# A change to a kernel

A Trainium2 kernel in raw Bass. Each change is traced through the code before it is run; then its result is given, and at the end why.

## The inputs

From the reference program:

~~~python
kernel_name = 'mk_adaln_attn_ffn_d2_seqx_r4_dc7b98'
~~~

The reference program's inputs, by name, type and shape:

~~~text
x: float32 [2, 1024, 256]
condB_tauraws: float32 [2]
cond_256: float32 [2, 64]
condB_bn2: float32 [2]
cond_1024: float32 [2, 256]
itok_B_0_2: int32 [2]
condB_zX: float32 [2]
condB_zY: float32 [2]
condB_zR: float32 [2]
itok_B_0_7: int32 [2]
L0_cond_tau_ctx: float32 []
L0_cond_Wg: float32 [256, 512]
L0_cond_bg: float32 [256]
L0_cond_Wn1: float32 [64, 256]
L0_cond_bn1: float32 [64]
L0_cond_Wsoma: float32 [256, 256]
L0_cond_bsoma: float32 [256]
L0_cond_Wtemp: float32 [256, 256]
L0_cond_btemp: float32 [256]
L0_cond_Wout: float32 [256, 256]
L0_cond_gamma: float32 [256]
L0_cond_beta: float32 [256]
L0_attn_ln1_w: float32 [256]
L0_attn_ln1_b: float32 [256]
L0_attn_in_proj_w: float32 [1160, 256]
L0_attn_conv_w: float32 [640, 4]
L0_attn_conv_b: float32 [640]
L0_attn_dt_bias: float32 [8]
L0_attn_A_log: float32 [8]
L0_attn_D: float32 [8]
L0_attn_norm_w: float32 [512]
L0_attn_out_proj_w: float32 [256, 512]
L0_attn_ln2_w: float32 [256]
L0_attn_ln2_b: float32 [256]
L0_attn_mlp_w1: float32 [1024, 256]
L0_attn_mlp_b1: float32 [1024]
L0_attn_mlp_w2: float32 [256, 1024]
L0_attn_mlp_b2: float32 [256]
L0_cond2_W1: float32 [256, 64]
L0_cond2_b1: float32 [64]
L0_cond2_v: float32 [64]
L0_ffn_keys: float32 [16, 256]
L0_ffn_w1: float32 [16, 1024, 256]
L0_ffn_b1: float32 [16, 1024]
L0_ffn_w2: float32 [16, 256, 1024]
L0_ffn_b2: float32 [16, 256]
L0_ffn_rw: float32 [16, 256]
L0_ffn_rb: float32 [16]
L1_attn_Wq: float32 [256, 256]
L1_attn_Wk: float32 [256, 256]
L1_attn_Wv: float32 [256, 256]
L1_attn_Wo: float32 [256, 256]
L1_attn_lambda_q1: float32 [32]
L1_attn_lambda_k1: float32 [32]
L1_attn_lambda_q2: float32 [32]
L1_attn_lambda_k2: float32 [32]
L1_attn_gamma: float32 [64]
L1_cond2_weight: float32 [8, 256, 256]
L1_cond2_bias: float32 [8, 256]
L1_ffn_wg: float32 [256, 8]
L1_ffn_w1: float32 [8, 256, 1024]
L1_ffn_b1: float32 [8, 1024]
L1_ffn_w2: float32 [8, 1024, 256]
L1_ffn_b2: float32 [8, 256]
~~~

## The kernel

This version passes the check below. Parts that the changes do not touch are left out, as marked.

~~~python
from contextlib import ExitStack
import numpy as np
import concourse.bass as bass
from concourse import mybir
F32 = mybir.dt.float32
I32 = mybir.dt.int32
U32 = mybir.dt.uint32
BF16 = mybir.dt.bfloat16
F32R = mybir.dt.float32r
ALU = mybir.AluOpType
ACT = mybir.ActivationFunctionType
AX = mybir.AxisListType
B, T, E = 2, 1024, 256
N = B * T
P = 128
NT = N // P
# ... lines 17 to 34 left out
ROWS = [("tau", 3), ("bn2", 2), ("gamma", 256), ("beta", 256), ("dtb", 8), ("alog", 8), ("dskip", 8),
        ("mlpb2", 256), ("rb", 16), ("zx", 2), ("zy", 2), ("zr", 2), ("lam", 128)]
# ... lines 37 to 39 left out
    at, out = 0, {}
# ... lines 41 to 51 left out
        at, n = CONST_AT[name]
# ... lines 53 to 80 left out
        def sb(name, shape, dt=F32):
            return ctx.enter_context(nc.sbuf_tensor(name, shape, dt))
# ... lines 83 to 294 left out
    def then(ins):
        count[0] += 1
        ins.then_inc(sem, 1)
        eng.wait_ge(sem, count[0])
# ... lines 299 to 337 left out
        def sb(name, shape, dt=F32):
            return ctx.enter_context(nc.sbuf_tensor(name, shape, dt))
# ... lines 340 to 438 left out
    Z, XT, BC, SEG, YD, YO, S = 0, 1, 2, 3, 5, 6, 7
    with ExitStack() as ctx:
        def sb(name, shape, dt=F32):
            return ctx.enter_context(nc.sbuf_tensor(name, shape, dt))
# ... lines 443 to 644 left out
        def sb(name, shape, dt=F32):
            return ctx.enter_context(nc.sbuf_tensor(name, shape, dt))
# ... lines 647 to 798 left out
        def sb(name, shape, dt=F32):
            return ctx.enter_context(nc.sbuf_tensor(name, shape, dt))
# ... lines 801 to 809 left out
        it = sb("it", [P, B], I32)
# ... lines 811 to 943 left out
NB = N // JOB
TOP = 3.0e38
def route_phase(nc, k):
    ps = k.ps
    KK, LG, LGT, TR, CNT = 0, 1, 2, (3, 4, 5, 6), 0
    BO = (7, 1, 2)
    with ExitStack() as ctx:
        def sb(name, shape, dt=F32):
            return ctx.enter_context(nc.sbuf_tensor(name, shape, dt))
# ... lines 953 to 972 left out
        one = sb("one", [1, 4])
# ... lines 974 to 1028 left out
        def _(sp):
            sp.wait_ge(k.r_sel, 1)
            load_first_mixture(sp, k, sp.value_load(k.first[0:1, 0:1], min_val=0, max_val=E0 - 1), 0)
# ... lines 1032 to 1043 left out
        def _(dve):
# ... lines 1045 to 1079 left out
            sums = ps[0:1, CNT, 0:NT * E0].rearrange("p (e b t) -> p e b t", e=E0, b=NB)
            then(nc.vector.tensor_reduce(a[:, :, :], sums, AX.X, ALU.add))
# ... lines 1082 to 1095 left out
            nc.vector.tensor_copy(k.first[:, :], sn[:, 0, 0:1]).then_inc(k.r_sel, 1)
# ... lines 1097 to 1137 left out
        last = nc.tensor.matmul(out, lhs[a], rhs[b], start=(start and n == 0), stop=(stop and n == 2), **kw)
# ... lines 1139 to 1148 left out
        def sb(name, shape, dt=F32):
            return ctx.enter_context(nc.sbuf_tensor(name, shape, dt))
# ... lines 1151 to 1284 left out
def laplace_phase(nc, k):
    ps = k.ps
    with ExitStack() as ctx:
        def sb(name, shape, dt=F32):
            return ctx.enter_context(nc.sbuf_tensor(name, shape, dt))
# ... lines 1290 to 1347 left out
                    nc.scalar.activation(k.qh[:, f, w * W:(w + 1) * W], ps[:, bank(w, f), :], ACT.Copy,
                                         scale=SCALE).then_inc(k.l_q, 1)
            keys(0)
            for w in range(1, NW):
                keys(w)
                queries(w - 1)
            queries(NW - 1)
        @block.gpsimd
        def _(pool):
            for b in range(B):
                y = k.hT[:, :, b * T:(b + 1) * T]
                s = nb[:, :, b * T:(b + 1) * T]
                nc.gpsimd.tensor_tensor(s[:, :, 1:T - 1], y[:, :, 0:T - 2], y[:, :, 2:T], ALU.add).then_inc(k.l_nb, 1)
                for at, of in ((0, 1), (T - 1, T - 2)):
                    nc.gpsimd.tensor_tensor(s[:, :, at:at + 1], y[:, :, of:of + 1], y[:, :, of:of + 1],
                                            ALU.add).then_inc(k.l_nb, 1)
            nc.gpsimd.memset(k.qz[:, :, :, :, :].bitcast(F32), 0.0).then_inc(k.l_zero, 1)
            pool.wait_ge(k.l_zero, 1)
            pool.wait_ge(k.l_ql, EB)
            for i in range(QZ):
                place_queries(nc, k, i)
        @block.vector
        def _(dve):
            then = chain(k, dve, "dve")
            def derivative(w):
                b, tok = w // 2, slice(w * W, (w + 1) * W)
                for f in range(EB):
                    y, o = k.hT[:, f, tok], du[:, f, tok]
                    then(nc.vector.tensor_scalar(o, y, z[:, 0, b:b + 1], z[:, 1, b:b + 1], ALU.mult, ALU.add))
                    then(nc.vector.tensor_tensor(o, o, y, ALU.mult))
                    dve.wait_ge(k.l_nb, 3 * (b + 1))
                    then(nc.vector.scalar_tensor_tensor(o, nb[:, f, tok], k.row("zy", b), o, ALU.mult, ALU.add))
                    dve.wait_ge(k.l_mm, EB * w + f + 1)
                    nc.vector.scalar_tensor_tensor(o, ps[:, bank(w, f), :], k.row("zx", b), o, ALU.mult,
                                                   ALU.add).then_inc(k.l_du, 1)
            def low_keys(w):
                for f in range(EB):
                    dve.wait_ge(k.l_k, EB * w + f + 1)
                    tok = slice(w * W, (w + 1) * W)
                    nc.vector.tensor_tensor(k.kl[:, f, tok], ps[:, bank(w, f), :], k.kh[:, f, tok],
                                            ALU.subtract).then_inc(k.l_kl, 1)
            def low_queries(w):
                tok = slice(w * W, (w + 1) * W)
                for f in range(EB):
                    dve.wait_ge(k.l_q, EB * w + f + 1)
                    nc.vector.scalar_tensor_tensor(k.ql[:, f, tok], ps[:, bank(w, f), :], SCALE, k.qh[:, f, tok],
                                                   ALU.mult, ALU.subtract).then_inc(k.l_ql, 1)
            then(nc.vector.tensor_scalar(z[:, 0, :], k.row("zr", 0, B), -1.0, None, ALU.mult))
            then(nc.vector.scalar_tensor_tensor(z[:, 1, :], k.row("zy", 0, B), -2.0, k.row("zr", 0, B), ALU.mult,
                                                ALU.add))
            derivative(0)
            derivative(1)
            low_keys(0)
            for w in range(2, NW):
                derivative(w)
                low_keys(w - 1)
                low_queries(w - 2)
            low_keys(NW - 1)
            low_queries(NW - 2)
            low_queries(NW - 1)
            for i in range(NT):
                dve.wait_ge(k.l_vm, i + 1)
                nc.vector.tensor_copy(k.v[:, i, :], ps[:, i % 8, 0:E]).then_inc(k.l_v, 1)
QZ = 3
def place_queries(nc, k, i):
    for n, part in enumerate((k.qh, k.ql)):
        for s in range(4):
            r = slice(32 * s, 32 * s + 32)
            last = nc.gpsimd.tensor_copy(k.qz[r, i % QZ, n, :, s, :], part[r, :, i * P:(i + 1) * P])
    last.then_inc(k.a_qz, 1)
HEADS = 4
UNITS = NT * HEADS
def attention_phase(nc, k):
    ps = k.ps
    TR, PV = 4, 6
    with ExitStack() as ctx:
        def sb(name, shape, dt=F32):
            return ctx.enter_context(nc.sbuf_tensor(name, shape, dt))
        pr = sb("pr", [P, 3, 2, T])
        dT = k.hT[:, :, 0:T].rearrange("p q (j t) -> p q j t", t=P)
# ... lines 1428 to 1433 stand in the diff
        maskb = sb("maskb", [P, P], BF16)
        lam = sb("lamt", [P, 68])
        block = ctx.enter_context(nc.Block())
        def unit(n):
            i, h = n // HEADS, n % HEADS
            return i, i % TB, h
        def groups(n):
            c = unit(n)[1]
            return [range(g, min(g + 4, c + 1)) for g in range(0, c + 1, 4)]
        at, first = 0, []
        for n in range(UNITS):
            first.append(at)
            at += len(groups(n))
        first.append(at)
        def half(n, u, wide):
            if unit(n)[1] < 4:
                return ps[:, 2 * u + n % 2, 0:wide]
            return ps[:, 2 * u:2 * u + 2, :].rearrange("p b t -> p (b t)")[:, 0:wide]
        @block.tensor
        def _(pe):
            def scores(n, u):
                i, c, h = unit(n)
                keys = (i - c) * P
                before = n - 1 if c >= 4 or (n and unit(n - 1)[1] >= 4) else n - 2
                if before >= 0:
                    pe.wait_ge(k.a_exp, 2 * before + u + 1)
                s = 2 * h + u
                f = s // 4
                qs = [k.qz[:, i % QZ, part, f, s % 4, :] for part in range(2)]
                wide = (c + 1) * P
                out = half(n, u, wide)
                if s == 0:
                    pe.wait_ge(k.a_qz, i + 1)
                for at in range(0, wide, W):
                    to = min(at + W, wide)
                    product3(nc, out[:, at:to], qs, [x[:, f, keys + at:keys + to] for x in (k.kh, k.kl)], True,
                             to < wide, skip_group_check=True)
# ... lines 1471 to 1477 stand in the diff
                    for j in blks:
                        last = nc.tensor.transpose(ps[:, TR + (first[n] + g) % 2, (j % 4) * P:(j % 4 + 1) * P],
                                                   pr[:, n % 3, 0, j * P:(j + 1) * P], k.const("ident"))
                    last.then_inc(k.a_tr, 1)
            def product(n):
                i, c, h = unit(n)
                if h == 0 and i >= 2:
                    pe.wait_ge(k.a_att, i - 1)
                for g, blks in enumerate(groups(n)):
                    pe.wait_ge(k.a_ev, first[n] + g + 1)
                    for j in blks:
                        last = nc.tensor.matmul(ps[:, PV + i % 2, h * 64:(h + 1) * 64], dT[:, n % 2, j, :],
                                                k.v[:, i - c + j, h * 64:(h + 1) * 64], start=(h == 0 and j == 0),
                                                stop=(j == c), skip_group_check=True)
                last.then_inc(k.a_pv, 1)
            pe.wait_ge(k.a_mask, 2)
            for n in range(UNITS + 2):
                if n >= 2:
                    turn(n - 2)
                if n < UNITS:
                    scores(n, 0)
                    scores(n, 1)
                if n >= 2:
# ... lines 1501 to 1509 stand in the diff
            nc.scalar.activation(lam[:, 64:66], lam[:, 64:66], ACT.Exp).then_inc(k.a_lexp, 1)
            def turn(n):
                for g, blks in enumerate(groups(n)):
                    act.wait_ge(k.a_tr, first[n] + g + 1)
                    if n >= 2 and g == 0:
                        act.wait_ge(k.a_pv, n - 1)
                    nc.scalar.copy(dT[:, n % 2, blks[0]:blks[-1] + 1, :],
                                   ps[:, TR + (first[n] + g) % 2, 0:len(blks) * P].rearrange("p (j t) -> p j t", t=P)
                                   ).then_inc(k.a_ev, 1)
            def exponentials(n, u):
                wide = (unit(n)[1] + 1) * P
                act.wait_ge(k.a_max, 2 * n + u + 1)
                if n >= 3 and u == 0:
                    act.wait_ge(k.a_tr, first[n - 2])
                nc.scalar.activation(pr[:, n % 3, u, 0:wide], half(n, u, wide), ACT.Exp, bias=nmax[:, n % 2, u:u + 1],
                                     accum_out=sums[:, u, n:n + 1]).then_inc(k.a_exp, 1)
            for n in range(UNITS + 2):
                if n >= 2:
                    turn(n - 2)
                if n < UNITS:
                    exponentials(n, 0)
                    exponentials(n, 1)
        @block.vector
        def _(dve):
            then = chain(k, dve, "dve")
            nc.vector.tensor_copy(identb[:, :], k.const("ident")).then_inc(k.a_mask, 1)
            nc.vector.tensor_copy(maskb[:, :], k.const("causal")).then_inc(k.a_mask, 1)
            l = k.row("lam", 0, 128).rearrange("p (a q d) -> p a q d", a=2, q=2)
            then(nc.vector.tensor_tensor(lam[:, 0:64].rearrange("p (a d) -> p a d", a=2), l[:, :, 0, :], l[:, :, 1, :],
                                         ALU.mult))
            nc.vector.tensor_reduce(lam[:, 64:66], lam[:, 0:64].rearrange("p (a d) -> p a d", a=2), AX.X,
                                    ALU.add).then_inc(k.a_lam, 1)
            dve.wait_ge(k.a_lexp, 1)
            then(nc.vector.tensor_tensor(lam[:, 66:67], lam[:, 65:66], lam[:, 64:65], ALU.subtract))
            then(nc.vector.tensor_scalar(lam[:, 67:68], lam[:, 66:67], -LAMBDA_INIT, None, ALU.add))
            def largest(n, u):
                wide = (unit(n)[1] + 1) * P
                dve.wait_ge(k.a_qk, 2 * n + u + 1)
                if n >= 2:
                    dve.wait_ge(k.a_exp, 2 * n - 3 + u)
                nc.vector.tensor_reduce(nmax[:, n % 2, u:u + 1], half(n, u, wide), AX.X, ALU.max,
                                        negate=True).then_inc(k.a_max, 1)
            def difference(n):
# ... lines 1553 to 1561 stand in the diff
                then(nc.vector.reciprocal(rc[:, :], sums[:, 0, HEADS * i:HEADS * (i + 1)]))
                heads = k.att[:, i, :].rearrange("p (h d) -> p h d", h=HEADS)
                nc.vector.tensor_tensor(heads, ps[:, PV + i % 2, 0:E].rearrange("p (h d) -> p h d", h=HEADS),
                                        rc[:, :].unsqueeze(2).to_broadcast([P, HEADS, 64]),
                                        ALU.mult).then_inc(k.a_att, 1)
                dve.wait_ge(k.a_att, i + 1)
                then(nc.vector.tensor_tensor(sq[:, :], k.att[:, i, :], k.att[:, i, :], ALU.mult))
                then(nc.vector.tensor_reduce(k.ms[:, i, :], sq[:, :].rearrange("p (h d) -> p h d", h=HEADS), AX.X,
                                             ALU.add))
            for n in range(UNITS):
                if n:
                    difference(n - 1)
                largest(n, 0)
                largest(n, 1)
                if n % HEADS == 2 and n > 2:
# ... lines 1577 to 1583 stand in the diff
        def _(act):
            nc.scalar.activation(k.ms[:, :, :], k.ms[:, :, :], ACT.Sqrt, bias=k.eps[:, 0:1],
                                 scale=1.0 / 64).then_inc(k.n_sd, 1)
        @block.vector
        def _(dve):
            then = chain(k, dve, "dve")
            dve.wait_ge(k.n_sd, 1)
            then(nc.vector.reciprocal(k.ms[:, :, :], k.ms[:, :, :]))
            then(nc.vector.tensor_scalar(k.ms[:, :, :], k.ms[:, :, :], 1.0 - LAMBDA_INIT, None, ALU.mult))
            heads = k.att[:, :, :].rearrange("p i (h d) -> p (i h) d", h=HEADS)
            scale = k.ms[:, :, :].rearrange("p i h -> p (i h)").unsqueeze(2).to_broadcast([P, NT * HEADS, 64])
            half = NT * HEADS // 2
            nc.vector.tensor_tensor(heads[:, 0:half], heads[:, 0:half], scale[:, 0:half], ALU.mult).then_inc(k.n_1, 1)
        @block.gpsimd
        def _(pool):
            pool.wait_ge(k.n_1, 1)
            heads = k.att[:, :, :].rearrange("p i (h d) -> p (i h) d", h=HEADS)
            scale = k.ms[:, :, :].rearrange("p i h -> p (i h)").unsqueeze(2).to_broadcast([P, NT * HEADS, 64])
            half = NT * HEADS // 2
            nc.gpsimd.tensor_tensor(heads[:, half:], heads[:, half:], scale[:, half:], ALU.mult)
def attention_out_phase(nc, k):
    with nc.Block() as block:
        @block.tensor
        def _(pe):
            for i in range(NT):
                if i >= 8:
                    pe.wait_ge(k.n_x, i - 7)
                for j in range(EB):
                    last = nc.tensor.matmul(k.ps[:, i % 8, 0:E], k.hT[:, j, i * P:(i + 1) * P], k.wo[:, j, :],
                                            start=(j == 0), stop=(j == EB - 1))
                last.then_inc(k.n_mm, 1)
        @block.vector
        def _(dve):
            for i in range(NT):
                dve.wait_ge(k.n_mm, i + 1)
                nc.vector.tensor_tensor(k.X[:, i, 0:E], k.X[:, i, 0:E], k.ps[:, i % 8, 0:E],
                                        ALU.add).then_inc(k.n_x, 1)
SLOTS = E1 * CAP
ST = SLOTS // P
OUTSIDE = 1.0e5
PIECES = 8
def subject_phase(nc, k):
    ps = k.ps
    with ExitStack() as ctx:
        def sb(name, shape, dt=F32):
            return ctx.enter_context(nc.sbuf_tensor(name, shape, dt))
        it = sb("it1", [1, B], I32)
        ws = sb("ws", [P, B, EB, E])
        bs = sb("bs", [P, B, EB])
        wgt = sb("wgt", [P, EB, E1])
        zero = sb("zero", [P, E])
        cT = sb("cT", [P, EB, N])
        lg = sb("lg1", [P, NT, E1])
        v8 = sb("v81", [P, NT, 8])
        i8 = sb("i81", [P, NT, 8], U32)
        ix = sb("ix", [P, NT])
        oh = sb("oh1", [P, NT, E1])
        base = sb("base1", [P, NT, E1])
        tot = sb("tot1", [P, NT, E1])
        keep = sb("keep", [P, NT])
        slot = sb("slot", [P, NT])
        tmp = sb("tmp1", [P, NT])
        LG, CUM = 0, 1
        block = ctx.enter_context(nc.Block())
        @block.sync
        def _(sp):
            sp.dma_start(it[:, :], k.d["itok1"].unsqueeze(0)).then_inc(k.s_it1, 16)
            sp.dma_start(wgt[:, :, :], k.d["wgt"]).then_inc(k.s_wgt, 16)
            sp.wait_ge(k.s_it1, 16)
            for b in range(B):
                s = sp.value_load(it[0:1, b:b + 1], min_val=0, max_val=NSUB - 1)
                sp.dma_start(ws[:, b, :, :], k.d["subw"][bass.ds(s, 1)].squeeze(0)).then_inc(k.s_ws[b], 16)
                sp.dma_start(bs[:, b, :], k.d["subb"][bass.ds(s, 1)].squeeze(0)).then_inc(k.s_ws[b], 16)
            sp.wait_ge(k.u_zero, 1)
            sp.dma_start(k.xs.rearrange("(p q) e -> p q e", p=P),
                         zero[:, :].unsqueeze(1).to_broadcast([P, ST, E])).then_inc(k.s_xz, 16)
            sp.wait_ge(k.s_xz, 16)
        @block.tensor
        def _(pe):
            for b in range(B):
# ... lines 1664 to 1704 left out
        def _(dve):
            then = chain(k, dve, "dve")
            nc.vector.memset(zero[:, :], 0.0).then_inc(k.u_zero, 1)
            wide = [P, NT, E1]
# ... lines 1709 to 1716 left out
            nc.vector.tensor_tensor(lg[:, :, :], lg[:, :, :], v8[:, :, 0:1].to_broadcast(wide),
                                    ALU.subtract).then_inc(k.u_sub, 1)
            then(nc.vector.tensor_copy(ix[:, :], i8[:, :, 0]))
            nc.vector.tensor_tensor(oh[:, :, :], k.const("iota", 0, E1).unsqueeze(1).to_broadcast(wide),
                                    ix[:, :].unsqueeze(2).to_broadcast(wide), ALU.is_equal).then_inc(k.u_oh, 1)
# ... lines 1722 to 1806 left out
        def sb(name, shape, dt=F32):
            return ctx.enter_context(nc.sbuf_tensor(name, shape, dt))
# ... lines 1809 to 1933 left out
def network(nc, d):
# ... lines 1935 to 1938 left out
    with ExitStack() as ctx:
        def sb(name, shape, dt=F32):
            return ctx.enter_context(nc.sbuf_tensor(name, shape, dt))
# ... lines 1942 to 1954 left out
        first = taken(nc)
        k.s_small, k.s_rows, k.s_wA, k.s_wB, k.s_x, k.s_xT_0, k.s_xT_1 = first("s_small s_rows s_wA s_wB s_x s_xT_0 s_xT_1")
        k.s_xT_2, k.s_xT_3, k.c_mm, k.c_evac, k.c_ctx, k.c_w2b, k.c_blend = first("s_xT_2 s_xT_3 c_mm c_evac c_ctx c_w2b c_blend")
        k.c_sg, k.c_out, k.c_tau, k.c_bdiff, k.c_bexp, k.c_var, k.c_sd = first("c_sg c_out c_tau c_bdiff c_bexp c_var c_sd")
        k.c_dve, k.c_init, k.c_norm, k.c_aff, k.c_hn = first("c_dve c_init c_norm c_aff c_hn")
        k.i_dt, k.i_evac, k.i_mm, k.i_dtA, k.i_sp, k.i_cs, k.i_expA = first("i_dt i_evac i_mm i_dtA i_sp i_cs i_expA")
        k.i_abs, k.i_ln, k.i_conv, k.i_pad, k.i_silu, k.s_ct, k.s_mw = first("i_abs i_ln i_conv i_pad i_silu s_ct s_mw")
        k.m_xst, k.m_xt, k.m_bcu, k.m_bc, k.m_G, k.m_E, k.m_seg = first("m_xst m_xt m_bcu m_bc m_G m_E m_seg")
        k.m_sz, k.m_z, k.m_M, k.m_xdt, k.m_y2, k.m_yd, k.m_h = first("m_sz m_z m_M m_xdt m_y2 m_yd m_h")
        k.m_y1, k.m_yo, k.m_xdd, k.m_S, k.m_yg, k.m_ss, k.m_xD = first("m_y1 m_yo m_xdd m_S m_yg m_ss m_xD")
        k.m_Gl, = first("m_Gl")
        k.o_evac, k.o_tr, k.o_x, k.o_mm, k.o_var, k.o_sd, k.o_add = first("o_evac o_tr o_x o_mm o_var o_sd o_add")
        k.p_act, k.p_up, k.p_x, k.p_down = first("p_act p_up p_x p_down")
        k.r_k2, k.r_kk, k.r_G, k.r_lg, k.r_wd, k.r_cnt, k.r_tr = first("r_k2 r_kk r_G r_lg r_wd r_cnt r_tr")
        k.r_lgT, k.r_lgE, k.r_boE, k.s_e2_0, k.s_e2_1 = first("r_lgT r_lgE r_boE s_e2_0 s_e2_1")
        k.r_wT, k.r_b2, k.r_bo, k.r_v, k.r_exp, k.r_sel, k.e_y = first("r_wT r_b2 r_bo r_v r_exp r_sel e_y")
        k.e_act, k.e_up, k.e_down, k.s_e_0, k.s_e_1, k.r_hi = first("e_act e_up e_down s_e_0 s_e_1 r_hi")
        k.e_s1, k.e_s2, k.e_cast, k.e_h1, k.e_lo, k.e_dhi = first("e_s1 e_s2 e_cast e_h1 e_lo e_dhi")
        k.t_1, k.t_2, k.t_3, k.t_4, k.s_it = first("t_1 t_2 t_3 t_4 s_it")
        k.q_tanh, k.q_a, k.q_vb, k.q_srow, k.q_row, k.q_col, k.q_e8 = first("q_tanh q_a q_vb q_srow q_row q_col q_e8")
        k.q_U, k.q_sum, k.q_D, k.q_out, k.q_pool, k.q_ex, k.q_exp = first("q_U q_sum q_D q_out q_pool q_ex q_exp")
        k.q_dex, k.m_tz, k.s_mw2, k.p_w, k.p_wh = first("q_dex m_tz s_mw2 p_w p_wh")
        k.p_in, k.p_inh, k.p_hi, k.p_lo = first("p_in p_inh p_hi p_lo")
        k.s_xT = [k.s_xT_0, k.s_xT_1, k.s_xT_2, k.s_xT_3]
        k.s_e = [k.s_e_0, k.s_e_1]
        k.s_e2 = [k.s_e2_0, k.s_e2_1]
        with ExitStack() as layer0:
            def arena(name, shape, dt=F32):
                return layer0.enter_context(nc.sbuf_tensor(name, shape, dt))
            k.win = arena("win", [P, EB, 1160])
            k.wop = arena("wop", [P, 4, E])
            k.c2w = arena("c2w", [P, EB, HID])
            k.keysT, k.rwT = (arena(n, [P, EB, E0]) for n in ("keysT", "rwT"))
            k.b2a = arena("b2a", [E0, E])
            k.hT = arena("hT", [P, EB, N])
            stream = layer0.enter_context(ExitStack())
            k.res0, k.hn = (stream.enter_context(nc.sbuf_tensor(n, [P, NT, E], F32)) for n in ("res0", "hn"))
            cond_phase(nc, k)
            with ExitStack() as mamba:
                def inner(name, shape, dt=F32):
                    return mamba.enter_context(nc.sbuf_tensor(name, shape, dt))
                k.post = inner("post", [P, CB, N])
                k.CT = inner("CT", [DS, N])
                k.rms = inner("rms", [P, NT])
                k.dt, k.dtA, k.ecs = (inner(n, [P, P]) for n in ("dt", "dtA", "ecs"))
                k.dth, k.gtr = (inner(n, [P, P], F32R) for n in ("dth", "gtr"))
                k.dtl = inner("dtl", [P, P])
                k.etot = inner("etot", [DS, P])
                k.expA = inner("expA", [P, NH])
                transpose_phase(nc, k, k.hn, k.hT, "ln1w", "ln1b", {"mm": k.t_1})
                inproj_phase(nc, k)
                k.yg = lambda i: k.post[:, 0:4, i * P:(i + 1) * P]
                ssd_phase(nc, k)
                outproj_phase(nc, k)
            with ExitStack() as mlp:
                k.mw1 = mlp.enter_context(nc.sbuf_tensor("mw1", [P, EB, FF], F32))
                k.mw2 = mlp.enter_context(nc.sbuf_tensor("mw2", [P, FB, E], F32))
                transpose_phase(nc, k, k.hn, k.hT, "ln2w", "ln2b", {"mm": k.t_2}, load_mlp(k))
                mlp_phase(nc, k)
            transpose_phase(nc, k, k.X, k.hT, None, None, {"mm": k.t_3})
            stream.close()
            k.hTh, k.hTl = (arena(n, [P, EB, N], F32R) for n in ("hTh", "hTl"))
            pooled = layer0.enter_context(ExitStack())
            k.pooled = pooled.enter_context(nc.sbuf_tensor("pooled", [P, NT, E], F32))
            pool_phase(nc, k)
            transpose_phase(nc, k, k.pooled, k.hT, None, None, {"mm": k.t_4})
            pooled.close()
            k.wE = arena("wE", [P, E0, NT])
            k.wT = k.win[:, :, :].rearrange("p j n -> p (j n)")[0:E0, 0:N]
            k.w1s = [arena(f"ew1s_{q}", [P, EB, FF]) for q in range(2)]
            k.w2s = [arena(f"ew2s_{q}", [P, FB, E]) for q in range(2)]
            k.b1s = [arena(f"eb1s_{q}", [P, FB]) for q in range(2)]
            k.jobs = arena("jobs", [1, JT["blk"] + (E0 + 1) * NB], I32)
            k.first = arena("first", [1, 1], I32)
            k.bo = [k.w1s[1][:, :, :].rearrange("p j (f e) -> p (j f) e", e=E), k.w2s[1]]
            k.w1p = [[arena(f"ew1_{q}{part}", [P, EB, FF], F32R) for part in "hl"] for q in range(2)]
            k.w2p = [[arena(f"ew2_{q}{part}", [P, FB, E], F32R) for part in "hl"] for q in range(2)]
            k.b1p = [arena(f"eb1_{q}", [P, FB]) for q in range(2)]
            route_phase(nc, k)
            experts_phase(nc, k)
        nc.clear_and_free_semaphores(first.handles)
        nc.all_engine_barrier()
# ... lines 2037 to 2043 stand in the diff
        k.s_wgt, k.s_xz, k.s_put, k.s_b2b, k.u_zero, k.u_mm, k.u_c = second("s_wgt s_xz s_put s_b2b u_zero u_mm u_c")
        k.u_lg, k.u_row, k.u_tr, k.u_oh, k.u_cum, k.u_sub, k.u_exp = second("u_lg u_row u_tr u_oh u_cum u_sub u_exp")
        k.v_tr, k.f_y, k.f_act, k.f_up, k.f_down, k.g_x = second("v_tr f_y f_act f_up f_down g_x")
        k.f_h1, k.f_h2, k.f_split, k.f_dhi, k.f_lo, k.v_hi, k.v_lo = second("f_h1 f_h2 f_split f_dhi f_lo v_hi v_lo")
        k.s_ws, k.s_f, k.s_ys = ([nc.alloc_semaphore(f"{n}{q}") for q in range(2)] for n in ("s_ws", "s_f", "s_ys"))
        k.s_xr = [nc.alloc_semaphore(f"s_xr{q}") for q in range(5)]
        k.s_take = [nc.alloc_semaphore(f"s_take{q}") for q in range(NT)]
        with ExitStack() as layer1:
            def arena(name, shape, dt=F32):
                return layer1.enter_context(nc.sbuf_tensor(name, shape, dt))
            with ExitStack() as attn:
                def inner(name, shape, dt=F32):
                    return attn.enter_context(nc.sbuf_tensor(name, shape, dt))
                k.hT = inner("hT1", [P, EB, N])
                k.wq, k.wk, k.wv, k.wo = (inner(n, [P, EB, E]) for n in ("wq", "wk", "wv", "wo"))
                k.qh, k.ql, k.kh, k.kl = (inner(n, [P, EB, N], F32R) for n in ("qh", "ql", "kh", "kl"))
                k.qz = inner("qz", [P, QZ, 2, EB, 4, P], F32R)
                k.v, k.att = inner("v", [P, NT, E]), inner("att", [P, NT, E])
                k.ms = inner("ms", [P, NT, HEADS])
                transpose_phase(nc, k, k.X, k.hT, None, None, {"mm": k.t_5})
                laplace_phase(nc, k)
                attention_phase(nc, k)
                attention_norm_phase(nc, k)
                transpose_phase(nc, k, k.att, k.hT, "gam", None, {"mm": k.t_6})
                attention_out_phase(nc, k)
            k.xs = nc.dram_tensor("slot_rows", (SLOTS, E), F32, kind="Internal").ap()
            k.ys = nc.dram_tensor("slot_results", (SLOTS, E), F32, kind="Internal").ap()
            k.put, k.take = arena("put", [P, NT], U32), arena("take", [P, NT], U32)
            k.gate = arena("gate", [P, NT])
            k.fw1 = [arena(f"fw1s_{q}", [P, EB, FF]) for q in range(2)]
            k.fw2 = [arena(f"fw2s_{q}", [P, FB, E]) for q in range(2)]
            k.fp1 = [arena(f"fp1_{part}", [P, EB, FF], F32R) for part in "hl"]
            k.fp2 = [arena(f"fp2_{part}", [P, FB, E], F32R) for part in "hl"]
            k.b2b = arena("b2b", [P, E1, E])
            k.xsT = [arena(f"xsT{part}", [P, EB, SLOTS], F32R) for part in "hl"]
            with nc.sbuf_tensor("rows2", [P, NT, E], F32) as k.rows2, nc.sbuf_tensor("hT2", [P, EB, N], F32) as k.hT:
                transpose_phase(nc, k, k.X, k.hT, None, None, {"mm": k.t_7})
                subject_phase(nc, k)
                dispatch_phase(nc, k)
            capacity_phase(nc, k)
            combine_phase(nc, k)
def blocks(w):
    return w.reshape(w.shape[0] // P, P, w.shape[1]).transpose(1, 0, 2)
def layout(v):
    a = {}
    x = v["x"].reshape(N, E)
    a["x"], a["xT"] = x, x.T
    for n, w in (("wsoma", "L0_cond_Wsoma"), ("wtemp", "L0_cond_Wtemp"), ("wout", "L0_cond_Wout"),
                 ("wn1", "L0_cond_Wn1"), ("wg", "L0_cond_Wg"), ("win", "L0_attn_in_proj_w"),
                 ("wop", "L0_attn_out_proj_w"), ("mw1", "L0_attn_mlp_w1"), ("mw2", "L0_attn_mlp_w2"),
                 ("keysT", "L0_ffn_keys"), ("rwT", "L0_ffn_rw"), ("wq", "L1_attn_Wq"), ("wk", "L1_attn_Wk"),
                 ("wv", "L1_attn_Wv"), ("wo", "L1_attn_Wo")):
        a[n] = blocks(v[w].T)
    a["c2w"] = blocks(v["L0_cond2_W1"])
    a["b2a"] = v["L0_ffn_b2"]
    a["itok0"] = v["itok_B_0_2"]
    a["itok1"] = v["itok_B_0_7"]
    a["subw"] = v["L1_cond2_weight"].transpose(0, 2, 1).reshape(NSUB, EB, P, E).transpose(0, 2, 1, 3)
    a["subb"] = v["L1_cond2_bias"].reshape(NSUB, EB, P).transpose(0, 2, 1)
    a["wgt"] = blocks(v["L1_ffn_wg"])
    a["fw1"] = v["L1_ffn_w1"].reshape(E1, EB, P, FF).transpose(0, 2, 1, 3)
    a["fw2"] = v["L1_ffn_w2"].reshape(E1, FB, P, E).transpose(0, 2, 1, 3)
    a["b2b"] = v["L1_ffn_b2"]
    a["ew1"] = v["L0_ffn_w1"].transpose(0, 2, 1).reshape(E0, EB, P, FF).transpose(0, 2, 1, 3)
    a["ew2"] = v["L0_ffn_w2"].transpose(0, 2, 1).reshape(E0, FB, P, E).transpose(0, 2, 1, 3)
    a["eb1"] = v["L0_ffn_b1"].reshape(E0, FB, P).transpose(0, 2, 1)
    def column(x):
        x = x.reshape(-1)
        if x.size < P:
            return np.concatenate([x, np.zeros(P - x.size, x.dtype)])[:, None]
        return x.reshape(x.size // P, P).T
    cols = {"bg": v["L0_cond_bg"], "bn1": v["L0_cond_bn1"], "bsoma": v["L0_cond_bsoma"], "btemp": v["L0_cond_btemp"],
            "ln1w": v["L0_attn_ln1_w"], "ln1b": v["L0_attn_ln1_b"], "convb": v["L0_attn_conv_b"],
            "normw": v["L0_attn_norm_w"], "ln2w": v["L0_attn_ln2_w"], "ln2b": v["L0_attn_ln2_b"],
            "mlpb1": v["L0_attn_mlp_b1"], "c2b1": v["L0_cond2_b1"], "c2v": v["L0_cond2_v"]}
    cols = {n: column(x) for n, x in cols.items()}
    cols["blend"] = v["cond_1024"].reshape(2, EB, P).transpose(2, 1, 0).reshape(P, 4)
    cols["wn2"] = np.concatenate([column(v["cond_256"][0]), column(v["cond_256"][1])], 1)
    cols["convw"] = v["L0_attn_conv_w"].reshape(CB, P, 4).transpose(1, 0, 2).reshape(P, 20)
    cols["gam"] = column(np.concatenate([v["L1_attn_gamma"]] * 4))
# ... lines 2124 to 2126 left out
    rows = {"tau": [v["condB_tauraws"], v["L0_cond_tau_ctx"]], "bn2": [v["condB_bn2"]], "gamma": [v["L0_cond_gamma"]],
# ... lines 2128 to 2130 left out
            "lam": [v["L1_attn_lambda_q1"], v["L1_attn_lambda_k1"], v["L1_attn_lambda_q2"], v["L1_attn_lambda_k2"]]}
# ... lines 2132 to 2148 left out
~~~

## The check

Each version is built for the chip and then run in the instruction-level simulator with its race detector on. The run must end, and the outputs must be finite and agree with the reference within bounds. A version can fail by a data race, a semaphore race, a deadlock, NaN or inf, wrong values, a read of memory that it has not written, or a refusal by the build. The simulator fills memory that was never written with NaN and refuses most reads of bytes that still belong to an earlier tile. The race detector takes semaphore waits and drains, with what follows from them, as order. Queue order serves between TensorE's matmuls and transposes, except in the row-tile case below; on another engine it does not order a compute instruction's write after an earlier compute instruction's read, whatever the distance. It also counts as data races, when nothing orders them, two engines on one PSUM bank and 32-partition quadrant, reads included; two matmuls from different row tiles of one tiling mode into one bank and quadrant; and two Pool instructions in which different Q7 cores both read or both write the same 16 partitions, the cores being counted from each operand's start partition. A wait on an engine's compute instruction covers its earlier compute instructions. Most reads of SBUF or PSUM bytes last written under another tensor's name are refused, padding included.

## Change 1, to the kernel above

~~~diff
--- before.py
+++ after.py
@@ -1428,6 +1428,7 @@
         nmax = sb("nmax", [P, 2, 2])
         sums = sb("sums", [P, 2, NT * HEADS])
         rr = sb("rr", [P, 2])
+        ratio = sb("ratio", [P, 3])
         rc = sb("rc", [P, HEADS])
         sq = sb("sqa", [P, E])
         identb = sb("identb", [P, P], BF16)
@@ -1471,7 +1472,7 @@
                 nc.tensor.matmul(out[:, c * P:wide], identb[:, :], maskb[:, :], start=False, stop=True,
                                  skip_group_check=True).then_inc(k.a_qk, 1)
             def turn(n):
-                pe.wait_ge(k.a_d, n + 1)
+                pe.wait_ge(k.a_dp if n % 2 else k.a_d, n // 2 + 1)
                 for g, blks in enumerate(groups(n)):
                     if first[n] + g >= 2:
                         pe.wait_ge(k.a_ev, first[n] + g - 1)
@@ -1501,9 +1502,21 @@
                     product(n - 2)
         @block.gpsimd
         def _(pool):
-            for i in range(QZ, NT):
-                pool.wait_ge(k.a_qk, 2 * HEADS * (i - QZ + 1))
-                place_queries(nc, k, i)
+            def difference(n):
+                wide = (unit(n)[1] + 1) * P
+                first, second = pr[:, n % 3, 0, 0:wide], pr[:, n % 3, 1, 0:wide]
+                pool.wait_ge(k.a_rr, n // 2 + 1)
+                nc.gpsimd.tensor_scalar(second, second, ratio[:, n % 3:n % 3 + 1], None, ALU.mult).then_inc(k.a_sc, 1)
+                pool.wait_ge(k.a_sc, n // 2 + 1)
+                nc.gpsimd.tensor_tensor(first, first, second, ALU.add).then_inc(k.a_dp, 1)
+            for i in range(NT):
+                if i >= 1 and i + QZ - 1 < NT:
+                    pool.wait_ge(k.a_qk, 2 * HEADS * i)
+                    pool.wait_ge(k.a_dp, 2 * i)
+                    place_queries(nc, k, i + QZ - 1)
+                    pool.wait_ge(k.a_qz, i + QZ)
+                for n in (HEADS * i + 1, HEADS * i + 3):
+                    difference(n)
         @block.scalar
         def _(act):
             act.wait_ge(k.a_lam, 1)
@@ -1553,9 +1566,14 @@
                 wide = (unit(n)[1] + 1) * P
                 dve.wait_ge(k.a_exp, 2 * n + 2)
                 then(nc.vector.reciprocal(rr[:, 0:1], sums[:, 1, n:n + 1]))
-                then(nc.vector.scalar_tensor_tensor(rr[:, 1:2], sums[:, 0, n:n + 1], rr[:, 0:1], lam[:, 67:68],
-                                                    ALU.mult, ALU.mult))
-                nc.vector.scalar_tensor_tensor(pr[:, n % 3, 0, 0:wide], pr[:, n % 3, 1, 0:wide], rr[:, 1:2],
+                r = ratio[:, n % 3:n % 3 + 1]
+                last = nc.vector.scalar_tensor_tensor(r, sums[:, 0, n:n + 1], rr[:, 0:1], lam[:, 67:68], ALU.mult,
+                                                      ALU.mult)
+                if n % 2:
+                    last.then_inc(k.a_rr, 1)
+                    return
+                then(last)
+                nc.vector.scalar_tensor_tensor(pr[:, n % 3, 0, 0:wide], pr[:, n % 3, 1, 0:wide], r,
                                                pr[:, n % 3, 0, 0:wide], ALU.mult, ALU.add).then_inc(k.a_d, 1)
             def collect(i):
                 dve.wait_ge(k.a_pv, HEADS * (i + 1))
@@ -1577,7 +1595,7 @@
                     collect(n // HEADS - 1)
             difference(UNITS - 1)
             collect(NT - 1)
-            dve.wait_ge(k.a_d, UNITS)
+            dve.wait_ge(k.a_d, UNITS // 2)
 def attention_norm_phase(nc, k):
     with nc.Block() as block:
         @block.scalar
@@ -2037,7 +2055,7 @@
         second = taken(nc)
         k.t_5, k.t_6, k.t_7, k.l_mm, k.l_km, k.l_vm, k.l_du = second("t_5 t_6 t_7 l_mm l_km l_vm l_du")
         k.l_q, k.l_k, k.l_v, k.l_nb, k.l_zero, k.l_qm, k.l_ql, k.l_kl = second("l_q l_k l_v l_nb l_zero l_qm l_ql l_kl")
-        k.a_qz, = second("a_qz")
+        k.a_qz, k.a_rr, k.a_sc, k.a_dp = second("a_qz a_rr a_sc a_dp")
         k.a_exp, k.a_qk, k.a_d, k.a_ev, k.a_tr, k.a_att, k.a_pv = second("a_exp a_qk a_d a_ev a_tr a_att a_pv")
         k.a_mask, k.a_lam, k.a_lexp, k.a_max, k.n_sd, k.n_1, k.n_mm = second("a_mask a_lam a_lexp a_max n_sd n_1 n_mm")
         [k.n_x] = second("n_x")
~~~

### Trace

1. The hunks in order.
 - A new SBUF tensor `ratio` [P, 3] F32.
 - PE `turn` waits on `a_dp` for odd n and `a_d` for even n, at n // 2 + 1.
 - The Pool block gains `difference` for odd units and interleaves it with `place_queries`. It touches `pr`, `ratio`, `qz`, `qh`, `ql`, `a_rr`, `a_sc`, `a_dp`, `a_qz` and `a_qk`.
 - DVE `difference` writes `ratio[:, n % 3]` and returns early for odd n.
 - The final DVE wait becomes `a_d >= UNITS // 2`.
 - Three semaphores are allocated: `a_rr`, `a_sc`, `a_dp`.

2. `ratio`: 12 bytes a partition before padding, so no space sum is needed. DVE writes column n % 3 under that name before any read: `last` reaches Pool through `a_rr`, and reaches the even-unit DVE read through `then(last)`. `rr[:, 1:2]` is no longer used. The printed groups of `second` are far fewer than those of `first`, whose handles are cleared and freed earlier, so three more names fit.

3. PE counts, with UNITS = 64. Unit 0 waits `a_d >= 1`, unit 1 `a_dp >= 1`, unit 2 `a_d >= 2`, unit 31 `a_dp >= 16`, unit 62 `a_d >= 32`, unit 63 `a_dp >= 32`. DVE increments `a_d` on 32 even units. Pool runs 4i+1 and 4i+3 for i in 0..15, giving 32 `a_dp` increments in unit order. The final DVE wait of 32 is met by unit 62.

4. Pool arithmetic on unit n = 1, slot 1, wide 128. `a_rr >= 1` follows the DVE op that itself follows `dve.wait_ge(k.a_exp, 2 * n + 2)`, so both exponential halves are written. `tensor_scalar` scales `second`, `a_sc >= 1` is awaited, then `tensor_tensor` adds into `first`. Unit 3 uses `a_rr` 2 and `a_sc` 2; unit 63 uses 32 and 32. The result is first + second * ratio with ratio = sum0 / sum1 * lam, the same formula as the fused op. Operands are SBUF fp32, all from partition 0, with a [P, 1] scalar; Pool touches no PSUM. The local names `first, second` shadow the outer `first` only inside that function, which does not index the outer list.

5. Can ACT overwrite slot n % 3 while Pool still reads it? The next writer is exp(n+3). `if n >= 3 and u == 0: act.wait_ge(k.a_tr, first[n - 2])` for unit n+3 means `first[n+1]`, hence all transposes of unit n. Those follow PE's `a_dp` wait for n, which follows both Pool ops. The u = 1 write follows on ACT behind the same wait. Unit 4 against unit 1: `first[2]` = 2 groups, covering units 0 and 1. For even n, `a_d` carries the same chain, and it covers DVE's read of `second`.

6. Can DVE rewrite `ratio` column n % 3 before Pool has read it? Unit n+3 writes it after `a_exp >= 2(n+3) + 2`, so after exp(n+3), which step 5 places after `a_dp` for n. Column 1: unit 1 read by Pool, unit 4 written by DVE. Ordered. A column read by DVE at even n and rewritten at n+3 is covered by the same chain through `a_d`.

7. DVE with the `then` removed on odd units: the ratio op of unit 1 reads `rr[:, 0:1]`, and unit 2's reciprocal writes it. DVE queue order does not serve here. Between them stand largest(2, 0) and largest(2, 1), each incrementing `a_max`. exp(2, 1) waits `a_max >= 6`, and unit 2's difference waits `a_exp >= 6` before its reciprocal. The wait on `a_max` covers earlier DVE instructions, the ratio op among them, so the write is ordered. At unit 62, exp(62, 1) waits `a_max >= 126` and closes the same way. The other direction, reciprocal then ratio op, keeps its `then`.

8. Did anything lean on `a_d` for odd units? PSUM reuse by scores depends on `a_exp`, itself behind `a_max`; the TR banks on `a_ev`; the PV banks on `a_att`; `dT` on `a_pv`; `nmax` on `a_exp`. None needs the dropped increments.

9. Pool cores. `place_queries` copies partitions 32s..32s+31 starting at 32s, so cores 0 and 1 do them all, whereas a 128-partition op gives 32..47 to core 2. The Trainium skill's GPSIMD page warns that consecutive Pool instructions are no barrier between cores.
 Before placing at trip i, `a_dp >= 2 * i` covers the earlier differences: i = 1 needs 2, from units 1 and 3; i = 13 needs 26. After placing, `a_qz >= i + QZ`: three placements in laplace, so i = 1 gives 4, and i = 13 gives 16. The increment is on the last copy, and a wait covers earlier ones. At i = 0 the predecessor is the laplace phase's placement, across a Block end; the same boundary has to order the DVE writes of `k.v` before PE reads them without a semaphore, and the norm phase's last Pool op, which carries no increment, before the next phase. So that boundary orders engines' work. At i = 14 and 15 nothing is placed, and the differences all share one core mapping.

10. `qz` reuse: trip i places index i+2 into slot (i+2) % 3, formerly index i−1. `a_qk >= 8i` covers units up to 4i−1. i = 1: 8, units 0..3, slot 0. i = 13: 104, units 0..51. Indices 3..15 are all placed, each once. PE still waits `a_qz >= i + 1` at s == 0.

11. Deadlock? PE step 3 runs turn(1), which needs Pool unit 1, which needs DVE difference(1), issued before largest(2). PE step 7, turn(5), needs Pool trip 1: `a_qk >= 8` was met by step 3, `a_dp >= 2` by units 1 and 3, whose DVE parts need exp up to 3. Scores of unit 12 need placement 3, done in that trip. DVE collect(0) at n = 6 needs product(3) at PE step 5, where turn(3) needs Pool unit 3; its DVE part was issued at n = 4. At the end, collect(15) needs product(63), which needs Pool unit 63, whose `a_rr` DVE has issued already. No cycle appears.

12. Semaphore races: `a_rr` rises only on DVE, `a_sc` and `a_dp` only on Pool, each in unit order with thresholds that one increment meets.

13. Forecast: the riskiest new access is the mix of 128-partition Pool ops with the 32-partition copies, closed by `pool.wait_ge(k.a_dp, 2 * i)` and `pool.wait_ge(k.a_qz, i + QZ)`. Next is the `rr` rewrite of step 7, closed by the exp wait. No fault remains in the printed lines, so a pass is expected.

Verdict before the run: it passes the check (chance of passing: 88 in 100).

### Result

The version passed the check. It also gave the right result on a Trainium2 chip.

## Why change 1 passed

A near version failed with a data race:

~~~text
RaceCondition: Serialization hazard (Pool instruction with Q7 core 2 reading SBUF partitions 32-47 then Pool instruction with Q7 core 0 reading SBUF partitions 32-47): the earlier instruction is Pool instruction #287 and engine Pool is only synchronized with Pool instructions through #286 when the current instruction issues; two Q7 cores both reading, or both writing, the same 16 SBUF partitions at the same time can corrupt data and hang the Pool engine (seen on trn2 hardware). Make the Pool engine wait for the earlier instruction's completion before it issues the current one.
Earlier instruction:
[cut]
~~~

From that version to this one:

~~~diff
--- before.py
+++ after.py
@@ -1513,5 +1513,7 @@
                 if i >= 1 and i + QZ - 1 < NT:
                     pool.wait_ge(k.a_qk, 2 * HEADS * i)
+                    pool.wait_ge(k.a_dp, 2 * i)
                     place_queries(nc, k, i + QZ - 1)
+                    pool.wait_ge(k.a_qz, i + QZ)
                 for n in (HEADS * i + 1, HEADS * i + 3):
                     difference(n)
~~~

The likeliest break was the mix of Pool work in the third hunk. `difference` runs over all 128 partitions, so core 2 serves partitions 32 to 47. `place_queries` copies `part[r, ...]` with r starting at 32 * s, and since cores are counted from the operand's start partition, core 0 serves 32 to 47 when s is 1. The message states the rule: two Q7 cores reading the same 16 partitions need a completion wait between them.

The near version lacks `pool.wait_ge(k.a_dp, 2 * i)` and `pool.wait_ge(k.a_qz, i + QZ)`. Its earlier instruction, #287, reads with core 2 and the later one with core 0, which fits a difference followed by a copy. Pool was synchronized through #286 only. That matches the code: `a_sc` is waited for the `tensor_scalar`, but nothing on Pool waits for the following `tensor_tensor`. The `a_qk` wait does not help: at i = 1 it needs 8, which scores of units 0 to 3 reach after `turn(1)`, before unit 3's `a_dp`. The pair is likely unit 3's `tensor_tensor` and a copy of placement 3.

The `a_dp` wait closes that direction. The `a_qz` wait closes the reverse one, copies followed by the next `tensor_scalar`; a version without only that line was not run.

The trace in hindsight. The forecast was right, and step 9 decided it: it named both core maps and both waits, with correct values (2 and 4 at i = 1, 26 and 16 at i = 13). Recounting found one false statement, which does not change the verdict: step 9 says that PE reads `k.v` without a semaphore, but `pe.wait_ge(k.a_mask, 2)` waits on DVE copies that are queued after the `k.v` writes, and a wait on an engine's compute instruction covers its earlier compute instructions. That pair is therefore no evidence about the Block boundary; the step's other example, the norm phase's last Pool op, is not affected. Step 9 also rested on an inference about the Block boundary, and step 2 on semaphore names partly left out; the pass settles both for this build and simulator run. The near run confirms the `a_dp` direction only. Step 7's chain for `rr` through `a_max` and `a_exp` agrees with the pass under the race detector.

To carry over. When full-partition Pool operations are interleaved with Pool copies that start at other partitions, check for a completion wait on the last instruction of each group, in both directions; a wait on an earlier one of the group does not cover it.
